# Retimed chunk pipeline for the fused GCN + Mamba kernel: smaller phase-C ring, twelve scan buffers, new stage slots, and moved ScalarE and VectorE work

A Trainium2 kernel in raw Bass, reviewed for correctness before it was run.

## The reference

~~~python
import numpy as np
import jax
import jax.numpy as jnp
def _softmax(x, axis=-1):
    return jax.nn.softmax(x, axis=axis)
def _gelu(x):
    return jax.nn.gelu(x, approximate=True)
def _silu(x):
    return jax.nn.silu(x)
def _sigmoid(x):
    return jax.nn.sigmoid(x)
def _layernorm(x, axis=-1, eps=1e-05):
    m = jnp.mean(x, axis=axis, keepdims=True)
    v = jnp.var(x, axis=axis, keepdims=True)
    return (x - m) / jnp.sqrt(v + eps)
def _scatter_add(tgt, idx, src, axis=0):
    return tgt.at[idx].add(src)
def _segment_sum(src, seg, n):
    return jax.ops.segment_sum(src, seg, n)
kernel_name = 'mk_adj_preln_d2_adj_r2_7ee320'
def setup_inputs(seed: int=0):
    np.random.seed(seed)
    _w = jnp.asarray
    def _rec_inputs():
        import jax
        import jax.numpy as jnp
        _gk = jax.random.key(seed)
        x = -0.0005207 + 1.001 * jax.random.normal(jax.random.fold_in(_gk, 1), (8192, 128), jnp.float32)
        _a = jax.random.bernoulli(jax.random.fold_in(_gk, 2), 0.00195312, (8192, 8192))
        _a = jnp.logical_or(_a, jnp.swapaxes(_a, -1, -2))
        _a = jnp.logical_or(_a, jnp.eye(8192, dtype=bool))
        _af = _a.astype(jnp.float32)
        _af = _af * jax.random.uniform(jax.random.fold_in(_gk, 3), (8192, 8192), jnp.float32, 0.05, 1)
        adj = _af
        return (x, adj)
    x, adj = _rec_inputs()
    def _L0_gnn_setup():
        import jax, jax.numpy as jnp
        import numpy as np
        N = 4096
        F_IN = 128
        F_OUT = 128
        key = jax.random.key(seed)
        k1, k2, k3, k4 = jax.random.split(key, 4)
        x = jax.random.normal(k1, (N, F_IN), dtype=jnp.float32)
        adj = jax.random.uniform(k2, (N, N), dtype=jnp.float32)
        bound = 1.0 / np.sqrt(F_IN)
        W = jax.random.uniform(k3, (F_OUT, F_IN), dtype=jnp.float32, minval=-bound, maxval=bound)
        b = jax.random.uniform(k4, (F_OUT,), dtype=jnp.float32, minval=-bound, maxval=bound)
        return {'x': x, 'adj': adj, 'W': W, 'b': b}
    _L0_gnn_all = _L0_gnn_setup()
    _L0_gnn_in = {k: v for k, v in _L0_gnn_all.items() if k in ('W', 'b')}
    del _L0_gnn_all
    def _L1_gnn_setup():
        import jax, jax.numpy as jnp
        import numpy as np
        from jax import lax
        D_MODEL = 128
        D_STATE = 16
        D_CONV = 4
        EXPAND = 2
        D_INNER = EXPAND * D_MODEL
        DT_RANK = (D_MODEL + 15) // 16
        N = 2048
        EPS = 1e-05
        def _mamba(h, w_in, conv_w, conv_b, w_xp, w_dt, b_dt, A_log, D_skip, w_out):
            L = h.shape[0]
            xz = h @ w_in
            xc, z = (xz[:, :D_INNER], xz[:, D_INNER:])
            xpad = jnp.pad(xc, ((D_CONV - 1, 0), (0, 0)))
            xconv = sum((xpad[k:k + L] * conv_w[:, k] for k in range(D_CONV))) + conv_b
            u = jax.nn.silu(xconv)
            dbc = u @ w_xp
            dt = jax.nn.softplus(dbc[:, :DT_RANK] @ w_dt + b_dt)
            B = dbc[:, DT_RANK:DT_RANK + D_STATE]
            C = dbc[:, DT_RANK + D_STATE:]
            A = -jnp.exp(A_log)
            dA = jnp.exp(dt[:, :, None] * A[None])
            dBu = dt[:, :, None] * B[:, None, :] * u[:, :, None]
            def step(hst, inp):
                dAt, dBut, Ct = inp
                hst = dAt * hst + dBut
                return (hst, hst @ Ct)
            _, ys = lax.scan(step, jnp.zeros((D_INNER, D_STATE), h.dtype), (dA, dBu, C))
            y = ys + u * D_skip
            y = y * jax.nn.silu(z)
            return y @ w_out
        key = jax.random.key(seed)
        ks = jax.random.split(key, 16)
        x = jax.random.normal(ks[0], (N, D_MODEL), dtype=jnp.float32)
        a = jax.random.uniform(ks[1], (N, N), dtype=jnp.float32)
        adj = a / a.sum(axis=1, keepdims=True)
        s = lambda fi, fo: 1.0 / np.sqrt(fi)
        gcn_w = jax.random.uniform(ks[2], (D_MODEL, D_MODEL), jnp.float32, -s(D_MODEL, 0), s(D_MODEL, 0))
        gcn_b = jnp.zeros((D_MODEL,), jnp.float32)
        ln_g = jnp.ones((D_MODEL,), jnp.float32)
        ln_b = jnp.zeros((D_MODEL,), jnp.float32)
        w_in = jax.random.normal(ks[3], (D_MODEL, 2 * D_INNER), jnp.float32) * s(D_MODEL, 0)
        conv_w = jax.random.normal(ks[4], (D_INNER, D_CONV), jnp.float32) * s(D_CONV, 0)
        conv_b = jnp.zeros((D_INNER,), jnp.float32)
        w_xp = jax.random.normal(ks[5], (D_INNER, DT_RANK + 2 * D_STATE), jnp.float32) * s(D_INNER, 0)
        w_dt = jax.random.normal(ks[6], (DT_RANK, D_INNER), jnp.float32) * s(DT_RANK, 0)
        b_dt = jnp.log(jnp.expm1(jnp.exp(jax.random.uniform(ks[7], (D_INNER,), jnp.float32, np.log(0.001), np.log(0.1)))))
        A_log = jnp.log(jnp.broadcast_to(jnp.arange(1, D_STATE + 1, dtype=jnp.float32), (D_INNER, D_STATE)))
        D_skip = jnp.ones((D_INNER,), jnp.float32)
        w_out = jax.random.normal(ks[8], (D_INNER, D_MODEL), jnp.float32) * s(D_INNER, 0)
        return dict(x=x, adj=adj, gcn_w=gcn_w, gcn_b=gcn_b, ln_g=ln_g, ln_b=ln_b, w_in=w_in, conv_w=conv_w, conv_b=conv_b, w_xp=w_xp, w_dt=w_dt, b_dt=b_dt, A_log=A_log, D_skip=D_skip, w_out=w_out)
    _L1_gnn_all = _L1_gnn_setup()
    _L1_gnn_in = {k: v for k, v in _L1_gnn_all.items() if k in ('gcn_w', 'gcn_b', 'ln_g', 'ln_b', 'w_in', 'conv_w', 'conv_b', 'w_xp', 'w_dt', 'b_dt', 'A_log', 'D_skip', 'w_out')}
    del _L1_gnn_all
    return {'x': x, 'adj': adj, 'L0_gnn_W': _L0_gnn_in['W'], 'L0_gnn_b': _L0_gnn_in['b'], 'L1_gnn_gcn_w': _L1_gnn_in['gcn_w'], 'L1_gnn_gcn_b': _L1_gnn_in['gcn_b'], 'L1_gnn_ln_g': _L1_gnn_in['ln_g'], 'L1_gnn_ln_b': _L1_gnn_in['ln_b'], 'L1_gnn_w_in': _L1_gnn_in['w_in'], 'L1_gnn_conv_w': _L1_gnn_in['conv_w'], 'L1_gnn_conv_b': _L1_gnn_in['conv_b'], 'L1_gnn_w_xp': _L1_gnn_in['w_xp'], 'L1_gnn_w_dt': _L1_gnn_in['w_dt'], 'L1_gnn_b_dt': _L1_gnn_in['b_dt'], 'L1_gnn_A_log': _L1_gnn_in['A_log'], 'L1_gnn_D_skip': _L1_gnn_in['D_skip'], 'L1_gnn_w_out': _L1_gnn_in['w_out']}
def reference(x, adj, L0_gnn_W, L0_gnn_b, L1_gnn_gcn_w, L1_gnn_gcn_b, L1_gnn_ln_g, L1_gnn_ln_b, L1_gnn_w_in, L1_gnn_conv_w, L1_gnn_conv_b, L1_gnn_w_xp, L1_gnn_w_dt, L1_gnn_b_dt, L1_gnn_A_log, L1_gnn_D_skip, L1_gnn_w_out):
    import jax
    import jax.numpy as jnp
    def _L0_gnn_ref(x, adj, W, b):
        import jax, jax.numpy as jnp
        import numpy as np
        N = 4096
        F_IN = 128
        F_OUT = 128
        D = jnp.sum(adj, axis=1)
        d_inv_sqrt = jnp.power(D + 1e-09, -0.5)
        adj_norm = adj * d_inv_sqrt[:, None] * d_inv_sqrt[None, :]
        h = adj_norm @ x
        out = h @ W.T + b
        return jax.nn.relu(out)
    def _L1_gnn_ref(x, adj, gcn_w, gcn_b, ln_g, ln_b, w_in, conv_w, conv_b, w_xp, w_dt, b_dt, A_log, D_skip, w_out):
        import jax, jax.numpy as jnp
        import numpy as np
        from jax import lax
        D_MODEL = 128
        D_STATE = 16
        D_CONV = 4
        EXPAND = 2
        D_INNER = EXPAND * D_MODEL
        DT_RANK = (D_MODEL + 15) // 16
        N = 2048
        EPS = 1e-05
        def _mamba(h, w_in, conv_w, conv_b, w_xp, w_dt, b_dt, A_log, D_skip, w_out):
            L = h.shape[0]
            xz = h @ w_in
            xc, z = (xz[:, :D_INNER], xz[:, D_INNER:])
            xpad = jnp.pad(xc, ((D_CONV - 1, 0), (0, 0)))
            xconv = sum((xpad[k:k + L] * conv_w[:, k] for k in range(D_CONV))) + conv_b
            u = jax.nn.silu(xconv)
            dbc = u @ w_xp
            dt = jax.nn.softplus(dbc[:, :DT_RANK] @ w_dt + b_dt)
            B = dbc[:, DT_RANK:DT_RANK + D_STATE]
            C = dbc[:, DT_RANK + D_STATE:]
            A = -jnp.exp(A_log)
            dA = jnp.exp(dt[:, :, None] * A[None])
            dBu = dt[:, :, None] * B[:, None, :] * u[:, :, None]
            def step(hst, inp):
                dAt, dBut, Ct = inp
                hst = dAt * hst + dBut
                return (hst, hst @ Ct)
            _, ys = lax.scan(step, jnp.zeros((D_INNER, D_STATE), h.dtype), (dA, dBu, C))
            y = ys + u * D_skip
            y = y * jax.nn.silu(z)
            return y @ w_out
        h = jax.nn.relu(adj @ x @ gcn_w + gcn_b)
        mu = h.mean(-1, keepdims=True)
        var = h.var(-1, keepdims=True)
        h = (h - mu) * lax.rsqrt(var + EPS) * ln_g + ln_b
        return _mamba(h, w_in, conv_w, conv_b, w_xp, w_dt, b_dt, A_log, D_skip, w_out)
    h = jnp.maximum(_layernorm(x, axis=-1), 0.0)
    x = x + _L0_gnn_ref(h, adj, L0_gnn_W, L0_gnn_b)
    h = jnp.maximum(_layernorm(x, axis=-1), 0.0)
    x = x + _L1_gnn_ref(h, adj, L1_gnn_gcn_w, L1_gnn_gcn_b, L1_gnn_ln_g, L1_gnn_ln_b, L1_gnn_w_in, L1_gnn_conv_w, L1_gnn_conv_b, L1_gnn_w_xp, L1_gnn_w_dt, L1_gnn_b_dt, L1_gnn_A_log, L1_gnn_D_skip, L1_gnn_w_out)
    return x
_drawn_inputs = setup_inputs
def setup_inputs(seed=0):
    import zlib
    import numpy as np
    out = dict(_drawn_inputs(seed))
    spreads = {'L1_gnn_gcn_b': (0.0, 0.356),
     'L1_gnn_ln_g': (1.0, 0.2),
     'L1_gnn_ln_b': (0.0, 0.1),
     'L1_gnn_conv_b': (0.0, 0.1),
     'L1_gnn_D_skip': (1.0, 0.2)}
    factors = {'L1_gnn_w_dt': 3.691}
    for name, (base, spread) in spreads.items():
        noise = np.random.default_rng([zlib.crc32(name.encode()), seed]).standard_normal(out[name].shape)
        drawn = base * np.exp(spread * noise) if base else spread * noise
        out[name] = jnp.asarray(drawn.astype(out[name].dtype))
    for name, factor in factors.items():
        out[name] = (out[name] * factor).astype(out[name].dtype)
    return out
~~~

## The kernel before

This version passed the check below.

Parts that the change does not touch are left out, as marked.

~~~python
import itertools
from contextlib import ExitStack
import concourse.bass as bass
from concourse import mybir
P = 128
N = 8192
F = 128
DI = 256
DS = 16
RANK = 8
HALVES = DI // P
STRIP = 1024
NS = N // STRIP
TPS = STRIP // P
BJ = 256
JT = BJ // P
NB = N // BJ
BPS = STRIP // BJ
BLOCK = JT * STRIP
MM = 512
RING = 7
RING_A = RING + 1
RING_C = 5
T = 512
NCH = N // T
ARENA = 25 * STRIP + T + 8
CPS = STRIP // T
CT = T // P
NBC = 2 * DS
RANKS = NBC
LOW = 2 * NBC
KP = LOW + NBC
KD = KP + RANK
CONV = 4
LN_EPS = 1e-5
DEG_EPS = 1e-9
HSB = 10
AHEAD = 12
KEPT = 1
DEGREE = 1
GCN, BIAS, STATS, AGGREGATE, NORMALISE = -24, -23, -22, -18, -17
TRANSPOSE, XZ, SILU, DBC, SPLIT = -13, -12, -8, -7, -6
DT, SOFTPLUS, WEIGHTED_U = -5, -4, -3
QSUM, NSUM = (9, 9, 9, 7), 6
LOAD_X1, SKIP, GATE, OUT, RESIDUAL, STORE = 22, 20, 21, 30, 31, 32
PJ = 2 * JT
S1B = 3
CSB = 3
SPARED = 3
F32 = mybir.dt.float32
F32R = mybir.dt.float32r
ALU = mybir.AluOpType
ACT = mybir.ActivationFunctionType
def pass_a_order(i):
    lower, upper = list(range(BPS * i)), list(range(BPS * (i + 1), NB))
    total, products = len(lower) + len(upper), len(lower)
    return [(lower if (n + 1) * products // total > n * products // total else upper).pop(0) for n in range(total)]
def chunk_at(g, stage):
    k, n = divmod(g - stage, DS)
    return k if n == 0 and 0 <= k < NCH else None
def build(nc, adj, x, w0t, b0, gcn_w, gcn_b, ln_g, ln_b, w_in, conv_rows, conv_b, w_x, w_dt, b_dt, a_log, d_skip,
          w_out, ident_in, out):
    x1_dram = nc.dram_tensor("x1_scratch", (P, N // P * F), F32, kind="Internal").ap()
    lower0_dram = nc.dram_tensor("lower0_scratch", (P, N), F32, kind="Internal").ap()
    c_dram = nc.dram_tensor("c_scratch", (NCH, DS * T), F32, kind="Internal").ap()
    upper1_dram = nc.dram_tensor("upper1_scratch", (P, N), F32, kind="Internal").ap()
    loads = [("A", i, s) for i in range(NS) for s in pass_a_order(i)]
    loads += [("B", i, s) for i in reversed(range(NS)) for s in reversed(range(BPS * (i + 1), NB))]
    pairs_of = {k: list(range((k // CPS + 1) * BPS // 2)) for k in range(NCH)}
    for k in (2, 3):
        pairs_of[k] = pairs_of[k][BPS // 2:] + pairs_of[k][:BPS // 2]
    loads += [("C", k, p) for k in (2, 3) for p in pairs_of[k][:BPS // 2]]
    loads += [("C", k, p) for k in (0, 1) for p in pairs_of[k]]
    loads += [("C", k, p) for k in (2, 3) for p in pairs_of[k][BPS // 2:]]
    loads += [("C", k, p) for k in range(4, NCH) for p in pairs_of[k]]
    load_at = {key: q for q, key in enumerate(loads)}
    slot_of, turn_of, last_in_slot = [], [], []
    for phase, _, _ in loads:
        slot = (slot_of[-1] + 1) % {"A": RING_A, "B": RING, "C": RING_C}[phase] if slot_of else 0
        earlier = [q for q, other in enumerate(slot_of) if other == slot]
        last_in_slot.append(earlier[-1] if earlier else None)
        turn_of.append(len(earlier) + 1)
        slot_of.append(slot)
    adds_at, blocks_at = {}, {}
    adds = blocks = 0
    for i in range(NS):
        for n, s in enumerate(pass_a_order(i)):
            adds += n > 0
            adds_at[load_at["A", i, s]] = adds + (n == 0)
            if s < BPS * i:
                blocks += 1
                blocks_at[load_at["A", i, s]] = blocks
        adds += BPS
    adds_per_strip = NB - 1
    assert adds == NS * adds_per_strip
    pieces_at = {}
    pieces = 0
    for q, (phase, i, _) in enumerate(loads):
        if phase == "B" and i < NS - 2:
            pieces += JT
            pieces_at[q] = pieces
        elif phase != "A":
            blocks += 1
            blocks_at[q] = blocks
    FIRST_SLOT, LAST_SLOT = GCN, DS * (NCH - 1) + STORE + 1
    slots = list(range(FIRST_SLOT - 1, LAST_SLOT))
    products = {g: [] for g in slots}
    units = {k: [(k, p, j) for p in pairs_of[k] for j in range(PJ)] for k in range(NCH)}
    ahead = BPS // 2 * PJ
    products[FIRST_SLOT - 1] = units[2][:ahead] + units[3][:ahead] + units[0]
    rest = units[1] + units[2][ahead:] + units[3][ahead:] + [unit for k in range(4, NCH) for unit in units[k]]
    handover = {0: FIRST_SLOT}
    end = DS * (NCH - 1) + GCN - 1
    n, due = 0, 0.0
    for g in range(FIRST_SLOT, end):
        due += (len(rest) - n - due) / (end - g) if g > DBC else n < len(units[1])
        while due >= 1 - 1e-6 and n < len(rest):
            k, p, j = rest[n]
            last = (p, j) == (pairs_of[k][-1], PJ - 1)
            if k > 3 and g < handover.get(k - 2, end) or last and g + 2 < DS * (k - S1B) + GCN + 6:
                break
            products[g].append(rest[n])
            n, due = n + 1, due - 1
            if last:
                handover[k] = g + 2
                assert g + 2 <= DS * k + GCN
    assert n == len(rest)
    block_end = {load_at["C", k, p]: g for g in slots for k, p, _ in products[g]}
    misc = []
    for g in range(FIRST_SLOT, LAST_SLOT):
        for stage, kinds in ((GCN, ["gcn"]), (OUT, ["out"]), (TRANSPOSE, ["tr"]), (XZ, ["xz0"]), (XZ + 1, ["xz1"]),
                             (XZ + 2, ["xz2"]), (XZ + 3, ["xz3"]), (DBC, ["dbc"]), (DT, ["dt0"]),
                             (DT + 1, ["dt1"])):
            k = chunk_at(g, stage)
            if k is not None:
                misc += [(kind, k) for kind in kinds]
    misc_at = {key: m for m, key in enumerate(misc)}
    with ExitStack() as ctx:
        def sb(name, shape, dt=F32):
            return ctx.enter_context(nc.sbuf_tensor(name, shape, dt))
        def sem(name):
            return ctx.enter_context(nc.semaphore(name))
        ring = sb("ring", [P, RING, BLOCK])
        diag_h1 = sb("diag_h1", [P, BPS * BLOCK])
        diag = diag_h1[:, :].rearrange("p (b c) -> p b c", b=BPS)
        h1 = diag_h1[:, 0:N]
        arena_offset = nc.sbuf_base
# ... lines 148 to 153 left out
        def work(cols):
            top[0] += cols
            assert top[0] <= ARENA
            return arena[:, top[0] - cols:top[0]]
        l0_sums = [work(STRIP) for _ in range(2)]
# ... lines 159 to 218 left out
        ps = ctx.enter_context(nc.psum_tensor("ps", [P, 8, MM], F32))
# ... lines 220 to 295 left out
        NORM_C = 2 * NS
# ... lines 297 to 305 left out
        def slot_block(slot):
            return ring[:, slot, :] if slot < RING else eighth
        def misc_of(kind, k):
            return misc_ps
        def evacuated(eng, kind, k):
            eng.wait_ge(misc_free, misc_at[kind, k] + 1)
        QUADS = DS // 4
        QUAD_CHUNKS = NCH - SPARED
# ... lines 314 to 329 left out
        def _(sp):
# ... lines 331 to 348 left out
            for i in range(NS):
                for s in pass_a_order(i):
                    load(load_at["A", i, s])
                for b in range(BPS):
                    if i:
                        sp.wait_ge(adds_done, adds_per_strip * i)
                        sp.wait_ge(diag_done, i)
                        sp.wait_ge(diag_in[b], 16 * i)
                    sp.dma_start(diag[:, b, :], adj[BPS * i + b, i]).then_inc(diag_in[b], 16)
            first_c = load_at["C", 2, pairs_of[2][0]]
            for q in range(load_at["B", NS - 2, NB - 1], first_c):
# ... lines 360 to 378 left out
        def _(pool):
            nc.gpsimd.memset(wdt_sb[:, :], 0.0).then_inc(cleared, 1)
            nc.gpsimd.memset(wx_sb[:, :, RANKS:LOW], 0.0).then_inc(cleared, 1)
            nc.gpsimd.memset(ones[:, :], 1.0).then_inc(consts_done, 1)
            nc.gpsimd.memset(minus_half[:, :], -0.5).then_inc(consts_done, 1)
            nc.gpsimd.memset(state[:, :, :], 0.0).then_inc(consts_done, 1)
            pool_steps = itertools.count(1)
            def norm_scale(m, cols):
# ... lines 387 to 389 left out
                else:
                    pool.wait_ge(norm_ready, m)
                nc.gpsimd.tensor_scalar(nmr[:, 0:cols], mv[:, 0:cols, 0], -1.0, None, ALU.mult)
                nc.gpsimd.tensor_scalar(base[:, 0:cols], mv[:, 0:cols, 1], LN_EPS, None, ALU.add)\
                    .then_inc(pool_step, 1)
# ... lines 395 to 397 left out
                pool.wait_ge(pow_done, m + 1)
                nc.gpsimd.tensor_tensor(nmr[:, 0:cols], nmr[:, 0:cols], rstd[:, 0:cols], ALU.mult)\
                    .then_inc(norm_ready, 1)
            def degree_scale(m):
                pool.wait_ge(base_ready, m + 1)
                pool.wait_ge(consts_done, 3)
                pool.wait_ge(norm_ready, m)
                nc.gpsimd.tensor_tensor(rstd[:, :], base[:, :], minus_half[:, :], ALU.pow).then_inc(pow_done, 1)
            for i in range(NS):
                norm_scale(2 * i, TPS)
                degree_scale(2 * i + 1)
            for n in range(NS):
                norm_scale(2 * NS + n, TPS)
            for g in range(FIRST_SLOT, LAST_SLOT):
                k = chunk_at(g, AGGREGATE)
                if k is not None:
                    norm_scale(3 * NS + k, CT)
                k = chunk_at(g, WEIGHTED_U)
                if k is not None:
                    if k >= 2:
                        pool.wait_ge(dbu_done, DS * (k - 1))
                    pool.wait_ge(dt_ready, k + 1)
                    pool.wait_ge(u_ready, k + 1)
                    nc.gpsimd.tensor_tensor(w[k % 2], dt[k % 2], u[k % 2], ALU.mult).then_inc(w_ready, 1)
                k = chunk_at(g, GATE)
                if k is not None:
                    pool.wait_ge(y_free, HALVES * (k + 1))
                    pool.wait_ge(sz_ready, k + 1)
                    nc.gpsimd.tensor_tensor(yg, yg, sz[k % 2], ALU.mult).then_inc(yg_ready, 1)
                if 0 <= g < NCH * DS:
                    buf = hs[g % HSB]
                    pool.wait_ge(state_saved, g + 1)
                    pool.wait_ge(c_in[g // 2 % CSB], 16 * (g // (2 * CSB) + 1))
                    c_row = csb[g // 2 % CSB][:, g % 2:g % 2 + 1, :].to_broadcast([P, HALVES, T])
                    nc.gpsimd.tensor_tensor(buf, buf, c_row, ALU.mult).then_inc(mult_done, 1)
                    k, n = divmod(g, DS)
                    if k < QUAD_CHUNKS and n % 4 == 2 and n >= 6:
                        q = g // 4 - 1
                        pool.wait_ge(quad_in, 16 * (q - k + 1))
                        first, second = (hs[(4 * q + j) % HSB] for j in range(2))
                        nc.gpsimd.tensor_tensor(first, first, second, ALU.add).then_inc(quad_done, 1)
                    if k < QUAD_CHUNKS and n % 4 == 3 and n < DS - 4:
                        pool.wait_ge(mult_done, g + 1)
                        pool.dma_start(hs_pairs[(g // 2 - 1) % (HSB // 2)], hs_pairs[g // 2 % (HSB // 2)],
                                       accum_op=ALU.add).then_inc(quad_in, 16)
                    if k < QUAD_CHUNKS and n % 2 and n >= DS - 4:
                        pool.wait_ge(mult_done, g + 1)
                        even = hs[(g - 1) % HSB]
                        nc.gpsimd.tensor_tensor(even, even, buf, ALU.add).then_inc(pair_done, 1)
                        if n == DS - 1:
                            pool.wait_ge(pair_done, 2 * (k + 1))
                            first = hs[(g - 3) % HSB]
                            nc.gpsimd.tensor_tensor(first, first, even, ALU.add).then_inc(quad_done, 1)
        @block.vector
        def _(dve):
# ... lines 453 to 473 left out
            def constants():
# ... lines 475 to 480 left out
                nc.vector.tensor_tensor(l1_stage[ranks, 0:DI], wdt_sb[ranks, :], wdt_parts[ranks, :].bitcast(F32),
                                        ALU.subtract).then_inc(wdt_low, 1)
                nc.vector.tensor_tensor(w_conv[:, :, :], w_conv[:, :, :],
                                        w_in_sb[:, 0:DI].unsqueeze(1).to_broadcast([P, CONV, DI]), ALU.mult)\
# ... lines 485 to 492 left out
            def scale_h0(i):
# ... lines 494 to 498 left out
                nc.vector.tensor_tensor(hv, hv, deg.unsqueeze(2).to_broadcast([P, TPS, F]),
                                        ALU.mult).then_inc(h0_ready, 1)
            total_adds = 0
            for i in range(NS):
# ... lines 503 to 516 left out
                for n, where in enumerate(order[2:]):
# ... lines 518 to 521 left out
                    if n == 4:
                        if i == 1:
                            constants()
                        if i == 2:
                            dve.wait_ge(wdt_placed, 16)
                            nc.vector.tensor_copy(wdt_parts[:, :], wdt_sb[0:KD, :]).then_inc(wdt_ready, 1)
                        dve.wait_ge(xs_in[i % 2], 16 * (i // 2 + 1))
                        if i:
# ... lines 530 to 539 left out
            def low_part(r, q, a):
# ... lines 541 to 550 left out
                nc.vector.tensor_tensor(halves(adj_parts[:, buf, 1, :]), piece_of(slot_block(slot_of[q]), a),
                                        halves(adj_parts[:, buf, 0, :].bitcast(F32)), ALU.subtract).then_inc(lo_ready, 1)
            def complete(n, stage):
                i = NS - 1 - n
                if stage == 0 and n:
# ... lines 556 to 596 left out
            for g in range(FIRST_SLOT, LAST_SLOT):
                for k in range(NCH):
                    if handover[k] != g:
                        continue
                    dve.wait_ge(blocks_done, blocks_at[load_at["C", k, pairs_of[k][-1]]])
                    sums_in = acc_c[k % 2] if k >= 2 else y_ps[:, k, :]
                    if k < CPS:
# ... lines 604 to 606 left out
                    elif k < CPS * (NS - 1):
                        dve.wait_ge(l1_back[k % S1B], 16 * ((k - CPS) // S1B + 1))
                        nc.vector.tensor_tensor(s1[k % S1B], sums_in, s1[k % S1B], ALU.add).then_inc(s1_ready, 1)
                    else:
                        dve.wait_ge(misc_full, misc_at["gcn", k - S1B] + 1)
                        nc.vector.tensor_copy(s1[k % S1B], sums_in).then_inc(s1_ready, 1)
                if 0 <= g < NCH * DS:
                    k, n = divmod(g, DS)
                    if n == 0:
                        dve.wait_ge(w_ready, k + 1)
                    dve.wait_ge(b_ready, g + 1)
                    if g:
                        dve.wait_ge(scan_done, 2 * g - 1)
                    nc.vector.tensor_tensor(dbu_ps[g % 2], w[k % 2],
                                            b_ps[g % 2].unsqueeze(1).to_broadcast([P, HALVES, T]), ALU.mult)\
                        .then_inc(dbu_done, 1)
                k = chunk_at(g, BIAS)
                if k is not None:
                    dve.wait_ge(misc_full, misc_at["gcn", k] + 1)
                    if k:
                        dve.wait_ge(misc_full, misc_at["tr", k - 1] + 1)
                    nc.vector.tensor_tensor(gbuf, rows(misc_of("gcn", k), CT),
                                            gb_sb[:, :].unsqueeze(1).to_broadcast([P, CT, F]), ALU.add)\
                        .then_inc(misc_free, 1)
                for t in range(CT):
                    k = chunk_at(g, STATS + t)
                    if k is not None:
                        if t == 0:
                            dve.wait_ge(normed, NORM_C + k)
                            dve.wait_ge(relu_done, k + 1)
                        ins = nc.vector.bn_stats(stats[:, t, :], gbuf[:, t, :])
                        if t == CT - 1:
                            ins.then_inc(stats_done, 1)
                k = chunk_at(g, AGGREGATE)
                if k is not None:
                    dve.wait_ge(stats_done, k + 1)
                    aggregate(CT)
                k = chunk_at(g, SPLIT)
                if k is not None:
                    dve.wait_ge(bc_high, k + 1)
                    low = parts[k % 2][LOW:KD, :]
                    nc.vector.tensor_tensor(low, misc_of("dbc", k)[LOW:KD, :], low.bitcast(F32), ALU.subtract)\
                        .then_inc(misc_free, 1)
                for h in range(HALVES):
                    k = chunk_at(g, SKIP + h)
                    if k is None:
                        continue
                    if h == 0:
                        dve.wait_ge(nsum_done, sums(k, DS - 1))
                        if k:
                            dve.wait_ge(misc_full, misc_at["out", k - 1] + 1)
                    nc.vector.scalar_tensor_tensor(yg[:, h, :], u[k % 2][:, h, :], cols_sb[:, 2, h:h + 1],
                                                   y_ps[:, h, :], ALU.mult, ALU.add).then_inc(y_free, 1)
                k = chunk_at(g, RESIDUAL)
                if k is not None:
                    dve.wait_ge(misc_full, misc_at["out", k] + 1)
                    dve.wait_ge(x1t_in, 16 * (k + 1))
                    nc.vector.tensor_tensor(x1t, rows(misc_of("out", k), CT), x1t, ALU.add)\
                        .then_inc(misc_free, 1)
                if 0 <= g < NCH * DS:
                    k, n = divmod(g, DS)
                    dve.wait_ge(da_ready, g + 1)
                    if k:
                        dve.wait_ge(state_saved, g - DS + 1)
                    if g >= HSB:
                        k_old, n_old = divmod(g - HSB, DS)
                        if k_old < QUAD_CHUNKS and n_old % 4:
                            dve.wait_ge(quad_done, (g - HSB) // 4 + 1)
                        else:
                            dve.wait_ge(nsum_done, sums(k_old, n_old))
                    dve.wait_ge(dbu_done, g + 1)
                    for h in range(HALVES):
                        nc.vector.tensor_tensor_scan(hs[g % HSB][:, h, :], da[g % 3][:, h, :], dbu_ps[g % 2][:, h, :],
                                                     state[:, h, n:n + 1], ALU.mult, ALU.add).then_inc(scan_done, 1)
        @block.tensor
        def _(pe):
            def arrived(q):
                pe.wait_ge(ring_in[slot_of[q]], 16 * turn_of[q])
                return slot_block(slot_of[q])
            def product(acc, h, s, blk, start, stop):
                for a in range(JT):
                    for c in range(STRIP // MM):
                        last = nc.tensor.matmul(acc[:, c, :], tile_of(h, JT * s + a),
                                                blk[:, (c * JT + a) * MM:(c * JT + a + 1) * MM],
                                                start=start and a == 0, stop=stop and a == JT - 1)
                return last
            pe.wait_ge(consts_done, 3)
            def diagonal(i):
                pe.wait_ge(h0_ready, i + 1)
                for b in range(BPS):
                    pe.wait_ge(diag_in[b], 16 * (i + 1))
                    last = product(acc0[i % 2], h0, BPS * i + b, diag[:, b, :], i == 0 and b == 0, b == BPS - 1)
                last.then_inc(diag_done, 1)
            def fold(i):
# ... lines 701 to 708 left out
            for i in range(NS):
                lower = [s for s in pass_a_order(i) if s < BPS * i]
                if i >= 2:
                    pe.wait_ge(part_ready, i - 1)
                kept = KEPT if i == NS - 1 else 0
                for n, s in enumerate(lower):
                    if n == min(AHEAD, len(lower) - BPS):
                        diagonal(i - 1)
                    if n == len(lower) - kept:
                        fold(i)
                    pe.wait_ge(h0_ready, s // BPS + 1)
                    product(acc0[i % 2], h0, s, arrived(load_at["A", i, s]), n == 0, False)\
                        .then_inc(blocks_done, 1)
# ... lines 722 to 793 left out
            def use_misc(key):
                if misc_at[key]:
                    pe.wait_ge(misc_free, misc_at[key])
                return misc_ps
            c_products(products[FIRST_SLOT - 1])
            for g in range(FIRST_SLOT, LAST_SLOT):
# ... lines 800 to 818 left out
                if not odd and QUAD_CHUNKS * DS // 2 <= G < NCH * DS // 2:
# ... lines 820 to 823 left out
                    for j in range(2):
                        for h in range(HALVES):
                            last = nc.tensor.matmul(y_ps[:, h, :], ident[:, :], hs[(2 * G + j) % HSB][:, h, :],
                                                    start=pair == 0 and j == 0,
                                                    stop=pair == DS // 2 - 1 and j == 1)
                    last.then_inc(nsum_done, 1)
                k = chunk_at(g, GCN)
                if k is not None:
                    pe.wait_ge(s1_ready, k + 1)
                    m_ps = use_misc(("gcn", k))
                    for t in range(CT):
                        last = nc.tensor.matmul(m_ps[:, t * F:(t + 1) * F], s1[k % S1B][:, t * P:(t + 1) * P],
                                                gw_sb[:, :], start=True, stop=True)
                    last.then_inc(misc_full, 1)
                k = chunk_at(g, OUT)
                if k is not None:
                    pe.wait_ge(yg_ready, k + 1)
                    m_ps = use_misc(("out", k))
                    for t in range(CT):
                        for h in range(HALVES):
                            last = nc.tensor.matmul(m_ps[:, t * F:(t + 1) * F], yg[:, h, t * P:(t + 1) * P],
                                                    wo_sb[:, h, :], start=h == 0, stop=h == HALVES - 1)
                    last.then_inc(misc_full, 1)
                k = chunk_at(g, TRANSPOSE)
                if k is not None:
                    pe.wait_ge(normed, NORM_C + k + 1)
                    m_ps = use_misc(("tr", k))
                    for t in range(CT):
                        last = nc.tensor.transpose(m_ps[:, t * P:(t + 1) * P], gbuf[:, t, :], ident[:, :])
                    last.then_inc(misc_full, 1)
                for c in range(2 * HALVES):
                    k = chunk_at(g, XZ + c)
                    if k is not None:
                        evacuated(pe, "tr", k)
                        m_ps = use_misc((f"xz{c}", k))
                        if c < HALVES:
                            pe.wait_ge(halo_done, k + 1)
                            pe.wait_ge(w_conv_ready, 1)
                            for tap in range(CONV):
                                last = nc.tensor.matmul(m_ps, w_conv[:, tap, c * P:(c + 1) * P],
                                                        h_t[:, 1 + tap:1 + tap + T],
                                                        start=tap == 0, stop=tap == CONV - 1)
                        else:
                            last = nc.tensor.matmul(m_ps, w_in_sb[:, c * P:(c + 1) * P], h_t[:, CONV:CONV + T],
                                                    start=True, stop=True)
                        last.then_inc(misc_full, 1)
                k = chunk_at(g, DBC)
                if k is not None:
                    pe.wait_ge(u_ready, k + 1)
                    m_ps = use_misc(("dbc", k))
                    for h in range(HALVES):
                        last = nc.tensor.matmul(m_ps[0:KD, :], wx_sb[:, h, :], u[k % 2][:, h, :],
                                                start=h == 0, stop=h == HALVES - 1)
                    last.then_inc(misc_full, 1)
                for h in range(HALVES):
                    k = chunk_at(g, DT + h)
                    if k is not None:
                        pe.wait_ge(wdt_ready, 1)
                        evacuated(pe, "dbc", k)
                        pe.wait_ge(c_copied, k + 1)
                        m_ps = use_misc((f"dt{h}", k))
                        nc.tensor.matmul(m_ps, wdt_parts[:, h * P:(h + 1) * P], parts[k % 2][:, :],
                                         start=True, stop=True).then_inc(misc_full, 1)
                c_products(products[g])
        @block.scalar
        def _(act):
# ... lines 890 to 931 left out
            def high_part(r, q, a):
# ... lines 933 to 935 left out
                if a == 0:
                    s = loads[q][2]
                    for layer, h in enumerate((h0, h1)):
                        if layer:
                            act.wait_ge(normed, NS + NS - s // BPS)
                        nc.scalar.activation(h_parts[:, blk % 2, layer, 0, :], h[:, JT * s * F:JT * (s + 1) * F],
                                             ACT.Copy).then_inc(h_hi_ready, 1)
# ... lines 943 to 961 left out
            def move_layer1(n, i):
                q = load_at["B", i, BPS * (i + 1)]
                if n:
                    act.wait_ge(pieces_done, pieces_at[q])
                else:
                    act.wait_ge(blocks_done, blocks_at[q])
                if n:
                    act.wait_ge(l1_out, 16 * n)
                nc.scalar.activation(halves(l1_stage), acc1, ACT.Copy).then_inc(l1_staged, 1)
                act.wait_ge(l1_staged, n + 1)
                act.dma_start(upper1_dram[:, i * STRIP:(i + 1) * STRIP], l1_stage).then_inc(l1_out, 16)
            layer1_input(0)
            r = 0
            for n, i in enumerate(reversed(range(NS - 2)), 1):
                strip_pieces = [(load_at["B", i, s], a) for s in reversed(range(BPS * (i + 1), NB)) for a in range(JT)]
                for m, (q, a) in enumerate(strip_pieces):
                    high_part(r, q, a)
                    r += 1
                    if m == (1 if n == 1 else 0):
                        move_layer1(n - 1, i + 1)
                    if m == 7:
                        layer1_input(n)
            move_layer1(NS - 2, 0)
            layer1_input(NS - 1)
            act.wait_ge(w_done, NS)
            act.wait_ge(normed, NORM_C)
            def evacuate(key, dst, **more):
                act.wait_ge(misc_full, misc_at[key] + 1)
                src = misc_of(*key)[0:dst.shape[0], :]
                nc.scalar.activation(dst, src, ACT.Identity if more else ACT.Copy, **more)\
                    .then_inc(misc_free, 1)
            for g in range(FIRST_SLOT, LAST_SLOT):
                if 1 <= g <= NCH * DS:
                    act.wait_ge(scan_done, 2 * g)
                    n = (g - 1) % DS
                    nc.scalar.activation(state[:, :, n:n + 1], hs[(g - 1) % HSB][:, :, T - 1:T], ACT.Copy)\
                        .then_inc(state_saved, 1)
                if 0 <= g + 2 < NCH * DS:
                    k, n = divmod(g + 2, DS)
                    if n == 0:
                        act.wait_ge(dt_ready, k + 1)
                    for h in range(HALVES):
                        last = nc.scalar.activation(da[(g + 2) % 3][:, h, :], dt[k % 2][:, h, :], ACT.Exp,
                                                    scale=a_sb[:, h, n:n + 1])
                    last.then_inc(da_ready, 1)
                if g == TRANSPOSE:
                    for b in range(2):
                        act.wait_ge(x1_out[b], 16 * NS // 2)
                    act.wait_ge(l1_out, 16 * (NS - 1))
                for k in range(CPS, CPS * (NS - 1)):
                    if max(handover[k] - 4, TRANSPOSE) == g:
                        if k >= S1B:
                            act.wait_ge(misc_full, misc_at["gcn", k - S1B] + 1)
                        act.dma_start(s1[k % S1B], upper1_dram[:, k * T:(k + 1) * T]).then_inc(l1_back[k % S1B], 16)
                k = chunk_at(g, LOAD_X1)
                if k is not None:
                    act.wait_ge(out_done, 16 * k)
                    act.dma_start(x1t, rows(x1_dram[:, k * T:(k + 1) * T], CT)).then_inc(x1t_in, 16)
                k = chunk_at(g, BIAS)
                if k is not None:
                    evacuated(act, "gcn", k)
                    nc.scalar.activation(gbuf, gbuf, ACT.Relu).then_inc(relu_done, 1)
                k = chunk_at(g, TRANSPOSE)
                if k is not None:
                    if k:
                        evacuated(act, "tr", k - 1)
                        nc.scalar.activation(h_t[:, 1:CONV], h_t[:, T + 1:T + CONV], ACT.Copy).then_inc(halo_done, 1)
                        act.wait_ge(halo_done, k + 1)
                    else:
                        nc.scalar.activation(h_t[:, 1:CONV], ident[:, 0:CONV - 1], ACT.Copy, scale=0.0)\
                            .then_inc(halo_done, 1)
                    evacuate(("tr", k), h_t[:, CONV:CONV + T], scale=ln_sb[:, 0:1], bias=ln_sb[:, 1:2])
                for c in range(2 * HALVES):
                    k = chunk_at(g, XZ + c)
                    if k is None:
                        continue
                    if c < HALVES:
                        evacuate((f"xz{c}", k), cv[:, c, :], bias=cols_sb[:, 0, c:c + 1], scale=1.0)
                    else:
                        if k >= 2:
                            act.wait_ge(yg_ready, k - 1)
                        evacuate((f"xz{c}", k), sz[k % 2][:, c - HALVES, :])
                k = chunk_at(g, SILU)
                if k is not None:
                    evacuated(act, "xz1", k)
                    nc.scalar.activation(u[k % 2], cv, ACT.Silu).then_inc(u_ready, 1)
                    evacuated(act, "xz3", k)
                    nc.scalar.activation(sz[k % 2], sz[k % 2], ACT.Silu).then_inc(sz_ready, 1)
                k = chunk_at(g, DBC)
                if k is not None:
                    act.wait_ge(misc_full, misc_at["dbc", k] + 1)
                    if k:
                        evacuated(act, "dbc", k - 1)
                        act.wait_ge(c_out, 16 * k)
                    nc.scalar.activation(parts[k % 2][:, :], misc_of("dbc", k)[0:KD, :], ACT.Copy).then_inc(bc_high, 1)
                    nc.scalar.activation(bcv[0:2 * DS, :], misc_of("dbc", k)[0:2 * DS, :], ACT.Copy)\
                        .then_inc(c_copied, 1)
                    act.wait_ge(c_copied, k + 1)
                    act.dma_start(c_dram[k:k + 1, :].rearrange("a (n t) -> (a n) t", n=DS), bcv[DS:2 * DS, :])\
                        .then_inc(c_out, 16)
                for h in range(HALVES):
                    k = chunk_at(g, DT + h)
                    if k is not None:
                        if k >= 2 and h == 0:
                            act.wait_ge(w_ready, k - 1)
                        evacuate((f"dt{h}", k), dt[k % 2][:, h, :], bias=cols_sb[:, 1, h:h + 1], scale=1.0)
                k = chunk_at(g, SOFTPLUS)
                if k is not None:
                    evacuated(act, "dt1", k)
                    nc.scalar.activation(dt[k % 2], dt[k % 2], ACT.Softplus).then_inc(dt_ready, 1)
                k = chunk_at(g, NORMALISE)
                if k is not None:
                    act.wait_ge(norm_ready, 3 * NS + k + 1)
                    g4 = [gbuf[:, t, :] for t in range(CT)]
                    normalise(g4, g4, CT, ACT.Identity)
                k = chunk_at(g, STORE)
                if k is not None:
                    evacuated(act, "out", k)
                    act.dma_start(rows(out[:, k * T:(k + 1) * T], CT), x1t).then_inc(out_done, 16)
            act.wait_ge(out_done, 16 * NCH)
def kernel(x, adj, L0_gnn_W, L0_gnn_b, L1_gnn_gcn_w, L1_gnn_gcn_b, L1_gnn_ln_g, L1_gnn_ln_b, L1_gnn_w_in,
           L1_gnn_conv_w, L1_gnn_conv_b, L1_gnn_w_xp, L1_gnn_w_dt, L1_gnn_b_dt, L1_gnn_A_log, L1_gnn_D_skip,
# ... lines 1084 to 1114 left out
    for name, a in laid_out.items():
        arrays[name] = np.ascontiguousarray(a)
        args[name] = nc.dram_tensor(name, arrays[name].shape, F32, kind="ExternalInput").ap()
    out = nc.dram_tensor("out", (P, N), F32, kind="ExternalOutput").ap()
# ... lines 1119 to 1122 left out
~~~

## The change

The change gives the scan stage more slack by taking one adjacency ring slot away from phase C (`RING_C = 4`) and using twelve `hs` buffers instead of ten, with the quad sums read later. The per-chunk stages move to new slots, so that the four xz products are spread out and the hand-over of each aggregate gets one more slot. For chunk 0 the start-up path is shortened: `u` is formed right after xz1 and `w[0]` is computed on VectorE. On ScalarE, the layer-1 normalisation is placed a little later among the high-part copies of each pass-B strip.

~~~diff
--- before.py
+++ after.py
@@ -19,9 +19,9 @@
 BLOCK = JT * STRIP
 MM = 512
 RING = 7
 RING_A = RING + 1
-RING_C = 5
+RING_C = 4
 T = 512
 NCH = N // T
 ARENA = 25 * STRIP + T + 8
 CPS = STRIP // T
@@ -33,17 +33,17 @@
 KD = KP + RANK
 CONV = 4
 LN_EPS = 1e-5
 DEG_EPS = 1e-9
-HSB = 10
+HSB = 12
 AHEAD = 12
 KEPT = 1
 DEGREE = 1
-GCN, BIAS, STATS, AGGREGATE, NORMALISE = -24, -23, -22, -18, -17
-TRANSPOSE, XZ, SILU, DBC, SPLIT = -13, -12, -8, -7, -6
+GCN, BIAS, STATS, AGGREGATE, NORMALISE = -26, -25, -23, -19, -18
+TRANSPOSE, XZ, SILU, DBC, SPLIT = -14, (-13, -11, -9, -8), -8, -7, -6
 DT, SOFTPLUS, WEIGHTED_U = -5, -4, -3
-QSUM, NSUM = (9, 9, 9, 7), 6
-LOAD_X1, SKIP, GATE, OUT, RESIDUAL, STORE = 22, 20, 21, 30, 31, 32
+QSUM, NSUM = (11, 11, 10, 8), 6
+LOAD_X1, SKIP, GATE, OUT, RESIDUAL, STORE = 22, 21, 22, 30, 32, 33
 PJ = 2 * JT
 S1B = 3
 CSB = 3
 SPARED = 3
@@ -68,11 +68,11 @@
     loads += [("B", i, s) for i in reversed(range(NS)) for s in reversed(range(BPS * (i + 1), NB))]
     pairs_of = {k: list(range((k // CPS + 1) * BPS // 2)) for k in range(NCH)}
     for k in (2, 3):
         pairs_of[k] = pairs_of[k][BPS // 2:] + pairs_of[k][:BPS // 2]
-    loads += [("C", k, p) for k in (2, 3) for p in pairs_of[k][:BPS // 2]]
+    loads += [("C", k, p) for k, n in ((2, BPS // 2), (3, 1)) for p in pairs_of[k][:n]]
     loads += [("C", k, p) for k in (0, 1) for p in pairs_of[k]]
-    loads += [("C", k, p) for k in (2, 3) for p in pairs_of[k][BPS // 2:]]
+    loads += [("C", k, p) for k, n in ((2, BPS // 2), (3, 1)) for p in pairs_of[k][n:]]
     loads += [("C", k, p) for k in range(4, NCH) for p in pairs_of[k]]
     load_at = {key: q for q, key in enumerate(loads)}
     slot_of, turn_of, last_in_slot = [], [], []
     for phase, _, _ in loads:
@@ -106,31 +106,31 @@
     slots = list(range(FIRST_SLOT - 1, LAST_SLOT))
     products = {g: [] for g in slots}
     units = {k: [(k, p, j) for p in pairs_of[k] for j in range(PJ)] for k in range(NCH)}
     ahead = BPS // 2 * PJ
-    products[FIRST_SLOT - 1] = units[2][:ahead] + units[3][:ahead] + units[0]
-    rest = units[1] + units[2][ahead:] + units[3][ahead:] + [unit for k in range(4, NCH) for unit in units[k]]
+    products[FIRST_SLOT - 1] = units[2][:ahead] + units[3][:PJ] + units[0]
+    rest = units[1] + units[2][ahead:] + units[3][PJ:] + [unit for k in range(4, NCH) for unit in units[k]]
     handover = {0: FIRST_SLOT}
-    end = DS * (NCH - 1) + GCN - 1
+    end = DS * (NCH - 1) + GCN - 2
     n, due = 0, 0.0
     for g in range(FIRST_SLOT, end):
         due += (len(rest) - n - due) / (end - g) if g > DBC else n < len(units[1])
         while due >= 1 - 1e-6 and n < len(rest):
             k, p, j = rest[n]
             last = (p, j) == (pairs_of[k][-1], PJ - 1)
-            if k > 3 and g < handover.get(k - 2, end) or last and g + 2 < DS * (k - S1B) + GCN + 6:
+            if k > 3 and g < handover.get(k - 2, end) or last and g + 3 < DS * (k - S1B) + GCN + 6:
                 break
             products[g].append(rest[n])
             n, due = n + 1, due - 1
             if last:
-                handover[k] = g + 2
-                assert g + 2 <= DS * k + GCN
+                handover[k] = g + 3
+                assert g + 3 <= DS * k + GCN
     assert n == len(rest)
     block_end = {load_at["C", k, p]: g for g in slots for k, p, _ in products[g]}
     misc = []
     for g in range(FIRST_SLOT, LAST_SLOT):
-        for stage, kinds in ((GCN, ["gcn"]), (OUT, ["out"]), (TRANSPOSE, ["tr"]), (XZ, ["xz0"]), (XZ + 1, ["xz1"]),
-                             (XZ + 2, ["xz2"]), (XZ + 3, ["xz3"]), (DBC, ["dbc"]), (DT, ["dt0"]),
+        for stage, kinds in ((GCN, ["gcn"]), (OUT, ["out"]), (TRANSPOSE, ["tr"]), (XZ[0], ["xz0"]), (XZ[1], ["xz1"]),
+                             (XZ[2], ["xz2"]), (XZ[3], ["xz3"]), (DBC, ["dbc"]), (DT, ["dt0"]),
                              (DT + 1, ["dt1"])):
             k = chunk_at(g, stage)
             if k is not None:
                 misc += [(kind, k) for kind in kinds]
@@ -412,9 +412,9 @@
                 k = chunk_at(g, AGGREGATE)
                 if k is not None:
                     norm_scale(3 * NS + k, CT)
                 k = chunk_at(g, WEIGHTED_U)
-                if k is not None:
+                if k:
                     if k >= 2:
                         pool.wait_ge(dbu_done, DS * (k - 1))
                     pool.wait_ge(dt_ready, k + 1)
                     pool.wait_ge(u_ready, k + 1)
@@ -640,14 +640,8 @@
                 k = chunk_at(g, AGGREGATE)
                 if k is not None:
                     dve.wait_ge(stats_done, k + 1)
                     aggregate(CT)
-                k = chunk_at(g, SPLIT)
-                if k is not None:
-                    dve.wait_ge(bc_high, k + 1)
-                    low = parts[k % 2][LOW:KD, :]
-                    nc.vector.tensor_tensor(low, misc_of("dbc", k)[LOW:KD, :], low.bitcast(F32), ALU.subtract)\
-                        .then_inc(misc_free, 1)
                 for h in range(HALVES):
                     k = chunk_at(g, SKIP + h)
                     if k is None:
                         continue
@@ -677,8 +671,17 @@
                     dve.wait_ge(dbu_done, g + 1)
                     for h in range(HALVES):
                         nc.vector.tensor_tensor_scan(hs[g % HSB][:, h, :], da[g % 3][:, h, :], dbu_ps[g % 2][:, h, :],
                                                      state[:, h, n:n + 1], ALU.mult, ALU.add).then_inc(scan_done, 1)
+                k = chunk_at(g, SPLIT)
+                if k is not None:
+                    dve.wait_ge(bc_high, k + 1)
+                    low = parts[k % 2][LOW:KD, :]
+                    nc.vector.tensor_tensor(low, misc_of("dbc", k)[LOW:KD, :], low.bitcast(F32), ALU.subtract)\
+                        .then_inc(misc_free, 1)
+                if chunk_at(g, WEIGHTED_U) == 0:
+                    dve.wait_ge(dt_ready, 1)
+                    nc.vector.tensor_tensor(w[0], dt[0], u[0], ALU.mult).then_inc(w_ready, 1)
         @block.tensor
         def _(pe):
             def arrived(q):
                 pe.wait_ge(ring_in[slot_of[q]], 16 * turn_of[q])
@@ -851,9 +854,9 @@
                     for t in range(CT):
                         last = nc.tensor.transpose(m_ps[:, t * P:(t + 1) * P], gbuf[:, t, :], ident[:, :])
                     last.then_inc(misc_full, 1)
                 for c in range(2 * HALVES):
-                    k = chunk_at(g, XZ + c)
+                    k = chunk_at(g, XZ[c])
                     if k is not None:
                         evacuated(pe, "tr", k)
                         m_ps = use_misc((f"xz{c}", k))
                         if c < HALVES:
@@ -978,9 +981,9 @@
                     high_part(r, q, a)
                     r += 1
                     if m == (1 if n == 1 else 0):
                         move_layer1(n - 1, i + 1)
-                    if m == 7:
+                    if m == 9:
                         layer1_input(n)
             move_layer1(NS - 2, 0)
             layer1_input(NS - 1)
             act.wait_ge(w_done, NS)
@@ -989,8 +992,11 @@
                 act.wait_ge(misc_full, misc_at[key] + 1)
                 src = misc_of(*key)[0:dst.shape[0], :]
                 nc.scalar.activation(dst, src, ACT.Identity if more else ACT.Copy, **more)\
                     .then_inc(misc_free, 1)
+            def silu_u(k):
+                evacuated(act, "xz1", k)
+                nc.scalar.activation(u[k % 2], cv, ACT.Silu).then_inc(u_ready, 1)
             for g in range(FIRST_SLOT, LAST_SLOT):
                 if 1 <= g <= NCH * DS:
                     act.wait_ge(scan_done, 2 * g)
                     n = (g - 1) % DS
@@ -1031,21 +1037,23 @@
                         nc.scalar.activation(h_t[:, 1:CONV], ident[:, 0:CONV - 1], ACT.Copy, scale=0.0)\
                             .then_inc(halo_done, 1)
                     evacuate(("tr", k), h_t[:, CONV:CONV + T], scale=ln_sb[:, 0:1], bias=ln_sb[:, 1:2])
                 for c in range(2 * HALVES):
-                    k = chunk_at(g, XZ + c)
+                    k = chunk_at(g, XZ[c])
                     if k is None:
                         continue
                     if c < HALVES:
                         evacuate((f"xz{c}", k), cv[:, c, :], bias=cols_sb[:, 0, c:c + 1], scale=1.0)
+                        if (c, k) == (1, 0):
+                            silu_u(0)
                     else:
                         if k >= 2:
                             act.wait_ge(yg_ready, k - 1)
                         evacuate((f"xz{c}", k), sz[k % 2][:, c - HALVES, :])
                 k = chunk_at(g, SILU)
                 if k is not None:
-                    evacuated(act, "xz1", k)
-                    nc.scalar.activation(u[k % 2], cv, ACT.Silu).then_inc(u_ready, 1)
+                    if k:
+                        silu_u(k)
                     evacuated(act, "xz3", k)
                     nc.scalar.activation(sz[k % 2], sz[k % 2], ACT.Silu).then_inc(sz_ready, 1)
                 k = chunk_at(g, DBC)
                 if k is not None:
~~~

## The check

The check is the build for the chip, then a run in the instruction-level simulator with its race detector on. The run must end, and the outputs must be finite and agree with the reference within bounds. The ways it can end:

A. it passes
B. a data race: two accesses to the same memory (SBUF, PSUM or DRAM) that nothing orders, a PSUM bank conflict among them
C. a semaphore race: a wait that different increments can meet, or an increment or clear that is not ordered with a wait and can change what the wait sees
D. deadlock or hang: instructions wait on each other for ever, whether the build finds the cycle, the simulator stops, or the run times out
E. NaN or inf turns up in an output or on the way
F. wrong values: finite, but they differ from the reference by more than the check allows
G. a read of memory that was never written or still holds another tile's data, or an access out of bounds
H. the build refuses the kernel: no space, an operand or instruction that the hardware rules do not allow, or a check of the builder such as low-precision accumulation
I. the chip stops the program with an error

## The review, before the run

**Least trusted: ScalarE's pass-B loop, `if m == 9: layer1_input(n)` (was 7).**

The loop walks `strip_pieces`, with s descending and JT = 2 pieces per block. NS = 8 and BPS = 4. The first trip is n = 1, i = 5, so s runs from 31 to 24 over 16 pieces. Pieces m = 0..7 are s = 31..28 (strip 7), and m = 8 is s = 27, a = 0 (strip 6).

At a == 0, `high_part` executes `act.wait_ge(normed, NS + NS - s // BPS)` before copying h1. For s = 28..31 this is 9. For s = 27 it is 8 + 8 - 6 = 10.

Who raises `normed`? NORM_C = 2*NS, and the tail waits `act.wait_ge(normed, NORM_C)` after `layer1_input(NS - 1)`. That gives eight counts from layer 0 and one per `layer1_input` call, in order of strip 7 - n. The body is not shown, but `normalise` is called in the same ScalarE block, and the waits on strips 7..0 (9..16) fit one count per call. Before the loop only `layer1_input(0)` has run, so `normed` is 9. The tenth count is `layer1_input(1)`.

With 7, that call stood directly after piece 7 and before piece 8, the last legal place. With 9, ScalarE reaches piece 8 first and waits for 10. The instruction that would supply it lies two pieces later in the same in-order stream. No other engine can release it. VectorE's `low_part` and TensorE's products then starve behind it.

Later trips are safe. n = 2 (i = 4) first needs strip 5 at s = 23, which is m = 16; n = 3 needs its strip at m = 24. Only n = 1 fails, and it always executes.

**Checked and found sound:**

- Hand-over asserts: `rest` has 556 units and `end` is 212. After the eight units of chunk 1, the rate is 548/218 ≈ 2.51 per slot. Hand-overs are -26, -16, 0, 4, 14, 24, ... 189, 214. The last equals 240 - 26, so `assert g + 3 <= DS * k + GCN` holds. No break condition fires.
- Load order against product order: both start with two pairs of chunk 2, one of chunk 3, then chunks 0 and 1. Five early pairs pass through four slots, where before six passed through five.
- Ring: the last B load is in slot 0 and the C loads go 1, 2, 3, 0. Slot 4 was last read by pass-B splitting, long before g = 0. One ring slot equals two `hs` buffers, so 10 → 12 matches RING_C 5 → 4; the allocation itself is not shown.
- `hs` reuse: quad heads are needed again at slots 12, 16, 20 and 24. With `QSUM` as offsets from the quad start, TensorE sums them at 11, 15, 18 and 20. SKIP at 21 follows.
- `misc_ps`: modulo 16 the uses are TR 2, XZ0 3, XZ1 5, GCN 6, XZ2 7, XZ3 8, DBC 9, DT 11 and 12, OUT 14. TensorE emits them in the order of `misc`, and each waits for all earlier evacuations. BIAS at 7 and RESIDUAL at 16 come in time.
- SPLIT after the scan: DT at slot 11 waits through `evacuated(pe, "dbc", k)`. The scan of slot 10 needs nothing that DT produces.
- `w_ready` has two producers: GpSimd's k = 1 increment waits for `dt_ready` 2. That follows chunk-0 scans, which follow VectorE's increment, so the counts are ordered.
- `w[0]` has no wait on `u_ready`, but `dt_ready` follows DBC, which waited on `u_ready`.
- `u_ready`: one increment per chunk, with chunk 0 moved. Reuse of `u` and `sz` is covered by `act.wait_ge(yg_ready, k - 1)` at XZ2, before SILU.
- `x1t`: STORE(k-1) at 16k+17 precedes LOAD_X1(k) at 16k+22, which waits on `out_done`.
- Numerics: the arithmetic is the same; `w[0]` only changes engine.

The stall comes in pass B, before any of the retimed chunk slots are reached.

Chances: A 4, B 1, C 1, D 91, E 0, F 1, G 1, H 1, I 0.
Forecast: D.

## The result

The version deadlocked.

~~~text
DeadlockException: Deadlock detected!
simulate(): machine quiescent with 19 timeline(s) still parked — deadlock:
  core 0 I-15999: parked on SemWait { wait: SyncWait { sync_type: semaphore, id: 131, ant_name: Some("normed"), wait_mode: sem_ge_imm, wait_value: Some(10), wait_reg: None }, receive_overhead_ns: 8 }
  core 0 I-16001: parked on DeviceAcquire { device: Engine { engine: Activation, component: WAIT_STAGE }, role: OTHER, parts: DeviceParts { mask: 65535, mode: 0 } }
  core 0 I-16003: parked on DeviceAcquire { device: Engine { engine: Activation, component: WAIT_STAGE }, role: OTHER, parts: DeviceParts { mask: 65535, mode: 0 } }
  core 0 I-16005: parked on DeviceAcquire { device: Engine { engine: Activation, component: WAIT_STAGE }, role: OTHER, parts: DeviceParts { mask: 65535, mode: 0 } }
  core 0 I-16006: parked on DeviceAcquire { device: Engine { engine: Activation, component: WAIT_STAGE }, role: OTHER, parts: DeviceParts { mask: 65535, mode: 0 } }
  core 0 I-16007: parked on DeviceAcquire { device: Engine { engine: Activation, component: WAIT_STAGE }, role: OTHER, parts: DeviceParts { mask: 65535, mode: 0 } }
  core 0 I-16008: parked on DeviceAcquire { device: Engine { engine: Activation, component: WAIT_STAGE }, role: OTHER, parts: DeviceParts { mask: 65535, mode: 0 } }
  core 0 I-16009: parked on DeviceAcquire { device: Engine { engine: Activation, component: WAIT_STAGE }, role: OTHER, parts: DeviceParts { mask: 65535, mode: 0 } }
  core 0 I-16010: parked on DeviceAcquire { device: Engine { engine: Activation, component: WAIT_STAGE }, role: OTHER, parts: DeviceParts { mask: 65535, mode: 0 } }
  core 0 I-2332: parked on SemWait { wait: SyncWait { sync_type: semaphore, id: 127, ant_name: Some("base_ready"), wait_mode: sem_ge_imm, wait_value: Some(19), wait_reg: None }, receive_overhead_ns: 8 }
  core 0 I-4705: parked on SemWait { wait: SyncWait { sync_type: semaphore, id: 151, ant_name: Some("h_hi_ready"), wait_mode: sem_ge_imm, wait_value: Some(10), wait_reg: None }, receive_overhead_ns: 7 }
  core 0 I-4706: parked on DeviceAcquire { device: Engine { engine: DVE, component: WAIT_STAGE }, role: OTHER, parts: DeviceParts { mask: 65535, mode: 0 } }
  core 0 I-4708: parked on DeviceAcquire { device: Engine { engine: DVE, component: WAIT_STAGE }, role: OTHER, parts: DeviceParts { mask: 65535, mode: 0 } }
  core 0 I-4710: parked on DeviceAcquire { device: Engine { engine: DVE, component: WAIT_STAGE }, role: OTHER, parts: DeviceParts { mask: 65535, mode: 0
~~~

## The repair

A later version passed the same check. Against the failing version:

~~~diff
--- before.py
+++ after.py
@@ -976,19 +976,19 @@
             layer1_input(0)
             r = 0
             for n, i in enumerate(reversed(range(NS - 2)), 1):
                 strip_pieces = [(load_at["B", i, s], a) for s in reversed(range(BPS * (i + 1), NB)) for a in range(JT)]
                 for m, (q, a) in enumerate(strip_pieces):
                     high_part(r, q, a)
                     r += 1
                     if m == (1 if n == 1 else 0):
                         move_layer1(n - 1, i + 1)
-                    if m == 9:
+                    if m == (7 if n == 1 else 9):
                         layer1_input(n)
             move_layer1(NS - 2, 0)
             layer1_input(NS - 1)
             act.wait_ge(w_done, NS)
             act.wait_ge(normed, NORM_C)
             def evacuate(key, dst, **more):
                 act.wait_ge(misc_full, misc_at[key] + 1)
                 src = misc_of(*key)[0:dst.shape[0], :]
                 nc.scalar.activation(dst, src, ACT.Identity if more else ACT.Copy, **more)\
~~~

## Why

The fault is the new position of one call in ScalarE's pass-B loop, `if m == 9:` followed by `layer1_input(n)`. Before the change the test was `m == 7`.

**Code order on ScalarE.** The sizes are NS = 8, BPS = 4, NB = 32, JT = 2. The first trip has n = 1 and i = 5, so `strip_pieces` takes s from 31 down to 24, two pieces per block. Pieces m = 0 to 7 belong to s = 31 to 28, and m = 8 is s = 27 with a = 0.

For a == 0, `high_part` copies h0, then executes `act.wait_ge(normed, NS + NS - s // BPS)` before it copies h1. For s = 28 to 31 the value is 16 - 7 = 9. For s = 27 it is 16 - 6 = 10.

`layer1_input(0)` stands before the loop and brings `normed` to 9. The tenth count belongs to `layer1_input(1)`. In the failing version that call comes after piece m = 9, so the waiter at m = 8 stands ahead of the holder in the same instruction stream. ScalarE cannot pass the wait, and the increment is never issued.

**The message.** I-15999 is parked on `normed` with `wait_value: Some(10)`, the value of the s = 27 block. The instructions after it are parked on the Activation `WAIT_STAGE`.

I-4705 waits for `h_hi_ready` at 10, with DVE instructions queued behind it. Each block gives two counts. Four blocks give 8, the h0 copy for s = 27 gives the ninth, and the h1 copy behind the `normed` wait would give the tenth. This is the same stop seen from VectorE.

I-2332 waits for `base_ready` at 19. If `norm_scale` waits for m + 1, as `degree_scale` visibly does, this is GpSimd at m = 18. It would then have finished m = 17, the scale for strip 6. On that reading the scale that `layer1_input(1)` needed was ready and ScalarE's own order was what was wrong. The wait inside `norm_scale` is in lines left out, so this reading is an inference.

**The repair.** `if m == (7 if n == 1 else 9):` is its only changed line. On trip n the first block that needs a new strip is at m = 8n, so the call may stand no later than after piece 8n - 1. That limit is 7 for n = 1 and 15 for n = 2, and it grows from there. The call at 9 therefore breaks only the first trip, and the repair puts that trip back to 7.

This is a cure: the increment again precedes its wait in program order, and the wait itself is untouched. The later version passed with `RING_C = 4`, `HSB = 12`, the new stage slots, the hand-over at g + 3, the moved SPLIT and VectorE's `w[0]` all unchanged. None of those had a part in the deadlock, and none makes the later version fail this check.

**Not settled.** The bodies of `layer1_input` and `normalise` are not printed, nor is the rest of the tool's list. That `layer1_input(1)` gives the tenth count rests on the wait values and on the repair. What the later position gains in time on the other trips is not shown.

## On a chip

The chip would hang too: ScalarE would wait for a count that only a later instruction in its own queue can give. The Trainium skill's PSUM page calls the ScalarE queue strict FIFO, and its page on debugging hangs lists unsatisfiable semaphore waits as a cause of kernel hangs. No chip run is shown.

## The review in hindsight

The review was right in letter and cause. The deciding step was to unroll the first trip of `strip_pieces` and evaluate `NS + NS - s // BPS` on each side of the strip boundary: 9 up to m = 7, then 10 at m = 8. It then placed `layer1_input(1)` after that wait in the same engine's order. The tool's parked wait on `normed` at 10 is the number it gave.

It also predicted that VectorE would starve behind ScalarE, which the `h_hi_ready` wait at 10 bears out. It cleared trips n = 2 and n = 3 by finding their first new strip at m = 16 and m = 24, and the repair keeps 9 there.

The body of `layer1_input` was left out. The review said so and argued from the counts that the visible waits require. The run and the repair show no flaw in its argument about the deadlock.

## What to carry to other kernels

When a producing call is moved inside an unrolled loop, find the first iteration whose wait needs that call's count, for each trip separately. The shortest or first trip can set the limit: here the limit was piece 8n - 1, so an index legal for n of 2 and above was too late for n = 1. If the wait and its only increment are on one in-order engine, the increment must come first in program order, because no other engine can release the wait.
